# A change to a kernel

A Trainium2 kernel in raw Bass. Each change is traced through the code before it is run; then its result is given, and at the end why.

## The inputs

The reference program's inputs, by name, type and shape:

~~~text
x: float32 [8, 100, 256]
ctx_1024: float32 [8, 361, 256]
L0_attn_Win_f: float32 [1024, 256]
L0_attn_convw_f: float32 [512, 4]
L0_attn_convb_f: float32 [512]
L0_attn_Wx_f: float32 [80, 512]
L0_attn_Wdt_f: float32 [512, 16]
L0_attn_bdt_f: float32 [512]
L0_attn_Alog_f: float32 [512, 32]
L0_attn_Dp_f: float32 [512]
L0_attn_Wout_f: float32 [256, 512]
L0_attn_ln_g_f: float32 [256]
L0_attn_ln_b_f: float32 [256]
L0_attn_Win_b: float32 [1024, 256]
L0_attn_convw_b: float32 [512, 4]
L0_attn_convb_b: float32 [512]
L0_attn_Wx_b: float32 [80, 512]
L0_attn_Wdt_b: float32 [512, 16]
L0_attn_bdt_b: float32 [512]
L0_attn_Alog_b: float32 [512, 32]
L0_attn_Dp_b: float32 [512]
L0_attn_Wout_b: float32 [256, 512]
L0_attn_ln_g_b: float32 [256]
L0_attn_ln_b_b: float32 [256]
L0_attn_Wfuse: float32 [256, 512]
L0_attn_bfuse: float32 [256]
L0_xattn_Wv: float32 [256, 256]
L0_xattn_Wk: float32 [256, 256]
L0_xattn_Wq: float32 [256, 256]
L0_xattn_Wo: float32 [256, 256]
L0_xattn_bo: float32 [256]
L0_ffn_Wg: float32 [256, 8]
L0_ffn_W1: float32 [8, 256, 1024]
L0_ffn_b1: float32 [8, 1024]
L0_ffn_W2: float32 [8, 1024, 256]
L0_ffn_b2: float32 [8, 256]
L0_ffn_Ws1: float32 [256, 1024]
L0_ffn_bs1: float32 [1024]
L0_ffn_Ws2: float32 [1024, 256]
L0_ffn_bs2: float32 [256]
~~~

## The kernel

This version passes the check below. Parts that the changes do not touch are left out, as marked.

~~~python
from contextlib import ExitStack
import numpy as np
import concourse.bass as bass
from concourse import mybir
F32 = mybir.dt.float32
F32R = mybir.dt.float32r
BF16 = mybir.dt.bfloat16
I32 = mybir.dt.int32
U32 = mybir.dt.uint32
ALU = mybir.AluOpType
ACT = mybir.ActivationFunctionType
AX = mybir.AxisListType
P = 128
B, L, D = 8, 100, 256
T = B * L
KD = D // P
DI = 2 * D
CT = DI // P
N = 32
R = D // 16
TAPS = 4
S = 361
# ... lines 23 to 26 left out
HD = D // H
HT = H // KD
F = 1024
FT = F // P
E = 8
EA = E + 1
EPS = 1e-5
SHARED = 0.1
LOG_MAX = 82.0
Q = 2
BQ = B // Q
TQ = T // Q
DIRS = 2
PADS = 4
CP = 2
W = CP * TQ
# ... lines 43 to 50 stand in the diff
SCALED_SLOTS, SB_DECAYS = 2, 2
INFLOW_BANK, DECAY_BANK, ROW_BANK, DTU_BANK = 2, 4, 6, 7
FIRST_DTU_BANKS, B_TOK_BANK = (3, 7), 2
BANK = 512
UNITS = FT * Q
GROUPS = H // 2
STEPS_OF = GROUPS // 2
PICKS = 2
TILES = (PICKS * T - E) // P + E
W1_AT, W2_AT, B1_AT = 0, KD * F, KD * F + FT * D
WP = B1_AT + FT
ID_AT, CW_AT = D, D + 1
RW = CW_AT + EA
W_SLOTS, X_SLOTS = 4, 5
LEVELS = (T - 1) // P + 1
# ... lines 66 to 71 left out
QUAD = 32
PAR = QUAD // HD
VW = 3 * HD
HEAD_CONSTS = 7
MASS_AT, PROJECT_AT, KEYS_AT, VALUES_AT = 1, 2, (3, 4), (5, 6)
QUADS = P // QUAD
FIRST_KEYS, FIRST_VALUES = (0, 1), (4, 5)
CONSTS = 12 + E
TURNS = 4
MIXW, MOEW = 16 * 11, 16 * 2
W1_LOADED = 16 * 2
V_TAP, V_CONVB, V_BDT, V_D, V_ALOG = 0, TAPS, TAPS + 1, TAPS + 2, TAPS + 3
VEC = TAPS + 3 + N
def place(i):
    s, n = divmod(i, N)
# ... lines 87 to 102 stand in the diff
        for d in range(DIRS):
            for k in range(KD):
                jobs.append((("xnT", d, k, q), "v" if d else "a"))
    def channels(name, d, owner):
        for c in range(CT):
            for q in range(Q):
                jobs.append(((name, d, c, q), owner))
    for d in range(DIRS):
        channels("u", d, "a")
    for d in range(DIRS):
        for q in range(Q):
            jobs.append((("x", d, q), "a"))
        channels("dt", d, "a")
# ... lines 116 to 135 left out
JOB = {key: n for n, (key, _) in enumerate(JOBS)}
OWNER = [owner for _, owner in JOBS]
COPIED = [OWNER[:n + 1].count(OWNER[n]) for n in range(len(JOBS))]
def decoder_layer(nc, x, ctxT, winT, wxT, wdtT, woutT, vec, ln_g, ln_b, wfuseT, bfuse,
                  wqT, wkT, wvT, woT, bo, wg, w1, b1, w2, b2, out):
    stack = ExitStack()
    with stack:
        def sb(name, shape, dt=F32, scope=stack):
            return scope.enter_context(nc.sbuf_tensor(name, shape, dt))
        def sem(name):
            return stack.enter_context(nc.semaphore(name))
# ... lines 147 to 162 left out
        row_sel = sb("row_sel", [96, N, P], BF16, scope=mixing)
        wx_sb = [sb(f"wx{d}", [P, CT, R + 2 * N], scope=mixing) for d in range(DIRS)]
# ... lines 165 to 167 left out
        neg_a = [sb(f"neg_a{d}", [P, CT * N], scope=mixing) for d in range(DIRS)]
# ... lines 169 to 172 left out
        xT = sb("xT", [P, 4, T], scope=mixing)
        mixer = ExitStack()
        dt_sb = [sb(f"dt{d}", [P, CT, T], scope=mixer) for d in range(DIRS)]
        dtu = [sb(f"dtu{d}", [P, CT, T], scope=mixer) for d in range(DIRS)]
        u_sb = [sb(f"u{d}", [P, CT, T], scope=mixer) for d in range(DIRS)]
        gate = [sb(f"gate{d}", [P, CT, T], scope=mixer) for d in range(DIRS)]
        b_parts = [sb(f"b_parts{d}", [96, T], BF16, scope=mixer) for d in range(DIRS)]
        early = ExitStack()
        win_sb = [sb(f"win{d}", [P, KD, 2 * DI], scope=early) for d in range(DIRS)]
        u_pad = [sb(f"u_pad{r}", [P, B, L + TAPS - 1], scope=early) for r in range(PADS)]
        part_mid = sb("part_mid", [N, T], BF16, scope=early)
        c_rows = sb("c_rows", [N, T], scope=early)
        early.close()
        xn_flat = xn_tok[:].rearrange("p b d -> p (b d)")
# ... lines 187 to 193 stand in the diff
        slot_size = BQ * CP * P
        scaled = [xT_flat[0:L, r * slot_size:(r + 1) * slot_size].rearrange("l (b c) -> l b c", b=BQ)
                  for r in range(SCALED_SLOTS)]
        b_tok = xT_flat[0:L, SCALED_SLOTS * slot_size:SCALED_SLOTS * slot_size + DIRS * B * N]
# ... lines 198 to 204 stand in the diff
        attn = ExitStack()
        xn2T = sb("xn2T", [P, KD, T], scope=attn)
        q_part = [[sb(f"q_{n}{i}", [P, KD, T], F32R, scope=attn) for n in "hl"] for i in range(PAR)]
        ctx_sb = [sb(f"ctx{r}", [P, KD, S], scope=attn) for r in range(2)]
        ctx_part = [[sb(f"ctx_{n}{r}", [P, KD, SE], F32R, scope=attn) for n in "hl"] for r in range(2)]
        wq_sb, wk_sb, wv_sb, wo_sb = (sb(n, [P, KD, D], scope=attn) for n in ("wq_sb", "wk_sb", "wv_sb", "wo_sb"))
        wk_part, wv_part = ([sb(f"{w}_{n}", [P, KD, D], F32R, scope=attn) for n in "hl"] for w in ("wk", "wv"))
        kT_part = [[sb(f"kT_{n}{r}", [P, KD, SE], F32R, scope=attn) for n in "hl"] for r in range(2)]
        v_sb = [sb(f"v{r}", [P, KT, H // PAR, VW], scope=attn) for r in range(2)]
        probs = [sb(f"probs{r}", [L, 2, KT * P], scope=attn) for r in range(2)]
        probsT = [[sb(f"probsT{r}{j}", [P, KT * L], scope=attn) for j in range(QUADS)] for r in range(2)]
        neg_max = sb("neg_max", [L, 2, H], scope=attn)
# ... lines 217 to 225 left out
        xn3T = sb("xn3T", [P, KD, T], scope=moe)
# ... lines 227 to 229 left out
        before = sb("before", [L, L], scope=moe)
# ... lines 231 to 242 left out
        shared_sum = sb("shared_sum", [P, KD, T], scope=moe)
        hidden = sb("hidden", [P, FT, T], scope=moe)
        cwT = sb("cwT", [EA, T], scope=moe)
        picks = sb("picks", [L, PICKS, B, E], scope=moe)
        route = {n: sb(f"route_{n}", [L, B, E], scope=moe)
                 for n in ("shifted", "exp", "prob", "tie", "rest", "both", "kept", "slot")}
# ... lines 249 to 261 left out
        rows_by_slot = nc.dram_tensor("rows_by_slot", [TILES * P, RW], F32, kind="Internal").ap()
        sums = nc.dram_tensor("sums", [T + P, D], F32, kind="Internal").ap()
# ... lines 264 to 297 left out
        rows_ready = sem("rows_ready")
# ... lines 299 to 308 left out
        pad_zeroed = sem("pad_zeroed")
        conv_ready = sem("conv_ready")
        u_ready = sem("u_ready")
        log_ready = sem("log_ready")
        dt_ready = sem("dt_ready")
        dtu_ready = sem("dtu_ready")
        log_a_ready = sem("log_a_ready")
        rate_ready = sem("rate_ready")
        neg_a_ready = sem("neg_a_ready")
        diag_ready = sem("diag_ready")
        parts_ready = sem("parts_ready")
        decay_zeroed = sem("decay_zeroed")
# ... lines 321 to 328 stand in the diff
        dtu_tok_ready = sem("dtu_tok_ready")
        b_tok_turned = sem("b_tok_turned")
        b_tok_ready = sem("b_tok_ready")
        scaled_ready = sem("scaled_ready")
        inflow_turned = sem("inflow_turned")
        inflow_ready = sem("inflow_ready")
        scan_done = sem("scan_done")
        product_ready = sem("product_ready")
        y_summed = sem("y_summed")
        last_half = sem("last_half")
        y_gated = sem("y_gated")
        probs_zeroed = sem("probs_zeroed")
# ... lines 341 to 382 left out
        def chunk(q):
            return slice(q * TQ, (q + 1) * TQ)
# ... lines 385 to 404 left out
        def spread(per_token, width):
            return per_token.broadcast_to([L, B, width])
        block = stack.enter_context(nc.Block())
        @block.sync
        def _(sp):
            for q in range(Q):
                half = slice(q * BQ, (q + 1) * BQ)
                sp.dma_start(x_tok[:, half, :], x[half].rearrange("b l d -> l b d")).then_inc(x_in[q], 16)
            for d in range(DIRS):
                sp.dma_start(win_sb[d][:], winT[d].rearrange("(k p) e -> p k e", p=P)).then_inc(win_in[d], 16)
                sp.dma_start(vec_sb[d][:], vec[d]).then_inc(vec_in, 16)
            for d in range(DIRS):
                sp.dma_start(wx_sb[d][:], wxT[d].rearrange("(c p) e -> p c e", p=P)).then_inc(mixw_in, 16)
                sp.dma_start(wdt_sb[d][:], wdtT[d]).then_inc(mixw_in, 16)
                sp.dma_start(wout_sb[d][:], woutT[d].rearrange("(c p) e -> p c e", p=P)).then_inc(mixw_in, 16)
            sp.dma_start(wfuse_sb[:], wfuseT.rearrange("(k p) e -> p k e", p=P)).then_inc(mixw_in, 16)
            sp.dma_start(lng_sb[:], ln_g).then_inc(mixw_in, 16)
            sp.dma_start(lnb_sb[:], ln_b).then_inc(mixw_in, 16)
# ... lines 423 to 452 stand in the diff
            for b in range(2):
                sp.dma_start(ctx_sb[b][:], ctxT[b].rearrange("(k p) s -> p k s", p=P)).then_inc(ctx_in[b], 16)
            def load_first(to, e, signal):
                at = bass.ds(e, 1)
                sp.dma_start(to[:, W1_AT:W2_AT].rearrange("p (k f) -> p k f", k=KD),
                             w1[at].rearrange("e (k p) f -> p (e k) f", p=P)).then_inc(signal, 16)
                sp.dma_start(to[:, B1_AT:WP], b1[at].rearrange("e p f -> p (e f)")).then_inc(signal, 16)
            def load_second(to, e, signal):
                sp.dma_start(to[:, W2_AT:B1_AT].rearrange("p (f d) -> p f d", f=FT),
                             w2[bass.ds(e, 1)].rearrange("e (f p) d -> p (e f) d", p=P)).then_inc(signal, 16)
            job_copied(sp, ("fuse", B // 2 - 1))
            load_first(w_shared, E, shared_in)
# ... lines 465 to 468 left out
            sp.dma_start(rows_by_slot.rearrange("(k p) w -> p k w", p=P),
                         blank_rows[:].unsqueeze(1).broadcast_to([P, TILES, RW])).then_inc(blanks_stored, 16)
            sp.dma_start(sums[T:T + P], blank_rows[:, 0:D]).then_inc(blanks_stored, 16)
# ... lines 472 to 476 left out
            def load_weights(k):
                r, turn = k % W_SLOTS, k - W_SLOTS + 1
                e = sp.value_load(expert_of[0:1, k:k + 1], min_val=0, max_val=E - 1)
                if turn > 0:
                    sp.wait_ge(tile_silu, FT * turn)
                load_first(w_tile[r], e, w1_in[r])
                if turn > 0:
                    sp.wait_ge(tile_done, turn)
# ... lines 485 to 505 left out
            sp.dma_start(out.rearrange("b l d -> (b l) d"), sums[0:T]).then_inc(out_stored, 16)
            sp.wait_ge(out_stored, 16)
        @block.gpsimd
        def _(pool):
# ... lines 510 to 533 left out
            fill(row_sel[:], 0.0)
            for part in range(3):
                where(row_sel[:], ALU.not_equal, 1.0, -part * N, [[-1, N], [0, P]], 1)
            assert made == CONSTS
            nc.gpsimd.tensor_tensor(x_tok[:], x_tok[:], bias_tok[:, 0:1, :].broadcast_to([L, B, D]), ALU.add
                                    ).then_inc(bias_added, 1)
            for d in range(DIRS):
                for c in range(CT):
                    g = d * CT + c
                    pool.wait_ge(soft_ready, g + 1)
                    nc.gpsimd.tensor_tensor(dt_sb[d][:, c, :], dt_sb[d][:, c, :], dtu[d][:, c, :], ALU.add
                                            ).then_inc(dt_ready, 1)
                    pool.wait_ge(dt_ready, g + 1)
# ... lines 547 to 562 stand in the diff
                st = states[i % RING][:].rearrange("p (c t) -> p c t", c=CP)
                nc.gpsimd.tensor_tensor(st, st, c_row[i % C_SLOTS][:].unsqueeze(1).broadcast_to([P, CP, TQ]),
# ... lines 565 to 572 stand in the diff
            pool.wait_ge(scan_done, STEPS)
            st = states[last % RING][:, 0:TQ]
            nc.gpsimd.tensor_tensor(st, st, c_row[last % C_SLOTS][:], ALU.mult).then_inc(product_ready, 1)
            def split_into(part, raw, done, count):
                high, low = part
                nc.gpsimd.tensor_tensor(high, raw, one[:].unsqueeze(2).broadcast_to(raw.shape), ALU.mult
                                        ).then_inc(done, 1)
                pool.wait_ge(done, count + 1)
                nc.gpsimd.tensor_tensor(low, raw, high.bitcast(F32), ALU.subtract).then_inc(done, 1)
            def split_context(b, r, loads):
                pool.wait_ge(ctx_in[r], 16 * loads)
                if not isinstance(b, int) or b >= 2:
                    pool.wait_ge(v_done, 2 * b - 2)
                split_into([part[:, :, 0:S] for part in ctx_part[r]], ctx_sb[r][:], ctx_split, 2 * b)
# ... lines 587 to 590 left out
            for n, (part, raw) in enumerate(((wk_part, wk_sb), (wv_part, wv_sb))):
                split_into([t[:] for t in part], raw[:], kv_split, 2 * n)
            for r in range(2):
                for part in ctx_part[r]:
                    nc.gpsimd.memset(part[:, :, S:].bitcast(F32), 0.0).then_inc(kv_split, 1)
# ... lines 596 to 600 left out
            nc.gpsimd.tensor_tensor(x_tok[:], x_tok[:], bias_tok[:, 1:2, :].broadcast_to([L, B, D]), ALU.add
# ... lines 602 to 609 left out
            constant(nc.gpsimd.iota(blank_rows[:, ID_AT:ID_AT + 1].bitcast(I32), [[0, 1]], base=T,
# ... lines 611 to 628 left out
            constant(nc.gpsimd.tensor_tensor(shared_out, shared_out, share[:].broadcast_to([P, FT * D]), ALU.mult))
# ... lines 630 to 654 left out
        def _(act):
# ... lines 656 to 663 left out
            for q in range(Q):
                for k in range(KD):
                    copy_out(("xnT", 0, k, q), xT[:, k, chunk(q)], bank(("xnT", 0, k, q))[:, 0:TQ])
            act.wait_ge(pad_zeroed, PADS)
            act.wait_ge(vec_in, 16 * DIRS)
            def copy_u(d, c):
                if d * CT + c >= PADS:
                    act.wait_ge(conv_ready, d * CT + c - PADS + 1)
                for q in range(Q):
                    key = ("u", d, c, q)
                    job_result(act, key)
                    nc.scalar.activation(u_sb[d][:, c, chunk(q)], bank(key)[:, 0:TQ], ACT.Identity,
                                         scale=vec_sb[d][:, c, V_TAP + TAPS - 1:V_TAP + TAPS],
                                         bias=vec_sb[d][:, c, V_CONVB:V_CONVB + 1]).then_inc(conv_opened, 1)
                    copy_out(key, u_pad[(d * CT + c) % PADS][:, q * BQ:(q + 1) * BQ, TAPS - 1:],
                             seqs(bank(key)[:, 0:TQ]))
            def silu_u(d, c):
                act.wait_ge(conv_ready, d * CT + c + 1)
                nc.scalar.activation(u_sb[d][:, c, :], u_sb[d][:, c, :], ACT.Silu).then_inc(u_ready, 1)
# ... lines 683 to 689 stand in the diff
                    nc.scalar.activation(rank_sb[:, chunk(q)], bank(key)[2 * N:2 * N + R, 0:TQ], ACT.Copy
                                         ).then_inc(rank_ready, 1)
                    nc.scalar.activation(b_rows[:, chunk(q)], bank(key)[0:N, 0:TQ], ACT.Copy).then_inc(rows_ready, 1)
                    copy_out(key, c_rows[:, chunk(q)], bank(key)[N:2 * N, 0:TQ])
            def softplus_parts(d, c):
                nonlocal steps
                v, e = gate[d][:, c, :], dtu[d][:, c, :]
                for q in range(Q):
                    copy_out(("dt", d, c, q), v[:, chunk(q)], bank(("dt", d, c, q))[:, 0:TQ], ACT.Identity,
                             bias=vec_sb[d][:, c, V_BDT:V_BDT + 1])
                job_copied(act, ("dt", d, c, Q - 1))
                nc.scalar.activation(e, v, ACT.Abs).then_inc(act_step, 1)
# ... lines 702 to 706 left out
            def gates(d):
                for c in range(CT):
                    act.wait_ge(soft_ready, d * CT + c + 1)
                    for q in range(Q):
                        copy_out(("z", d, c, q), gate[d][:, c, chunk(q)], bank(("z", d, c, q))[:, 0:TQ], ACT.Silu)
# ... lines 712 to 735 left out
            def scale_tokens(i):
                d, q, _, n = place(i)
                turn, s = TURNED_STEPS[i] - 1, i // N
                act.wait_ge(dtu_tok_ready, 2 * (s + 1))
                if turn >= SCALED_SLOTS:
                    act.wait_ge(inflow_turned, turn - SCALED_SLOTS + 1)
                for b in range(BQ):
                    at = (d * B + q * BQ + b) * N + n
                    ins = nc.scalar.activation(scaled[turn % SCALED_SLOTS][:, b, :], dtu_tok[s % 2][:, b, :],
                                               ACT.Identity, scale=b_tok[:, at:at + 1])
                ins.then_inc(scaled_ready, 1)
            def exponents(i, to, signal):
                d, q, cp, n = place(i)
                for j in range(CP):
                    c = cp * CP + j
                    nc.scalar.activation(
                        seqs(to[:, j * TQ:(j + 1) * TQ])[:, :, 1:],
# ... lines 753 to 759 stand in the diff
                turn = TURNED_STEPS[i] - 1
                if turn >= SB_DECAYS:
                    act.wait_ge(scan_done, i - TURN_EVERY * SB_DECAYS + 1)
                exponents(i, sb_decay[turn % SB_DECAYS], sb_decay_ready)
            act.wait_ge(b_tok_turned, 1)
            nc.scalar.activation(b_tok, ps[0:L, B_TOK_BANK, 0:DIRS * B * N], ACT.Copy).then_inc(b_tok_ready, 1)
            for h in range(2):
                copy_dtu(0, h, FIRST_DTU_BANKS[h])
            act.wait_ge(b_tok_ready, 1)
            scale_tokens(0)
            act.wait_ge(decay_zeroed, 1 + SB_DECAYS)
            act.wait_ge(dt_ready, DIRS * CT)
# ... lines 772 to 776 left out
            for i in range(1, STEPS, 2):
                if i > 1:
                    bank_decays(i)
                if i + 3 < STEPS:
                    scale_tokens(i + 3)
                    sb_decays(i + 3)
                s, n = divmod(i, N)
# ... lines 784 to 793 left out
            def copy_mixed(d, k, q):
                j, key = d * KD + k, ("mixT", d, k, q)
                copy_out(key, xT[:, j, chunk(q)], bank(key)[:, 0:TQ], ACT.Identity,
# ... lines 797 to 800 left out
            def high_queries(m, q):
                job_result(act, ("qT", m, q))
                for i in range(PAR):
                    ins = nc.scalar.activation(q_part[i][0][:, m, chunk(q)], bank(("qT", m, q))[:, 0:TQ],
# ... lines 805 to 808 left out
            for k in range(KD):
                copy_out(("xn2T", k, 0), xn2T[:, k, chunk(0)], bank(("xn2T", k, 0))[:, 0:TQ])
# ... lines 811 to 849 left out
            for q in range(Q):
                for k in range(KD):
                    copy_out(("xn3T", k, q), xn3T[:, k, chunk(q)], bank(("xn3T", k, q))[:, 0:TQ])
            act.wait_ge(shared_in, W1_LOADED + 16)
            for u in range(UNITS):
                q, ft = divmod(u, FT)
                act.wait_ge(hid_ready, u + 1)
                nc.scalar.activation(hidden[:, ft, chunk(q)], ps[:, u % 2, 0:TQ], ACT.Silu,
# ... lines 858 to 861 left out
                if u == ROWS_AT:
                    act.wait_ge(cwT_done, 1)
                    for q in range(Q):
                        nc.scalar.activation(cwT[:, chunk(q)], ps[0:EA, ROW_BANKS[q], 0:TQ], ACT.Copy
                                             ).then_inc(cwT_ready, 1)
            for q in range(Q):
                act.wait_ge(shared_done, q + 1)
                nc.scalar.activation(shared_sum[:, 1, chunk(q)], ps[:, 4 + 2 * q + 1, 0:TQ], ACT.Copy
# ... lines 870 to 880 left out
        def _(pe):
            def turned(key, src, how):
                job_bank_free(pe, key)
                q = key[-1]
                for b in range(BQ):
                    to = bank(key)[:, b * L:(b + 1) * L]
                    if how is order[0]:
                        mm = nc.tensor.transpose(to, src(q * BQ + b), how)
                    else:
                        mm = nc.tensor.matmul(to, src(q * BQ + b), how, start=True, stop=True)
                mm.then_inc(job_done, 1)
            def product(key, rows, cols, pairs):
                job_bank_free(pe, key)
                for n, (lhsT, rhs) in enumerate(pairs):
                    mm = nc.tensor.matmul(bank(key)[0:rows, 0:cols], lhsT, rhs, start=(n == 0),
# ... lines 896 to 905 left out
            def three(to, w, x, first, last):
                for n, (i, j) in enumerate(((0, 0), (0, 1), (1, 0))):
                    mm = nc.tensor.matmul(to, w[i], x[j], start=(first and n == 0), stop=(last and n == 2))
# ... lines 909 to 916 left out
            def in_product(name, half, d):
                for c in range(CT):
                    for q in range(Q):
                        product((name, d, c, q), P, TQ, [
                            (win_sb[d][:, k, half * DI + c * P:half * DI + (c + 1) * P],
                             xT[:, d * KD + k, chunk(q)]) for k in range(KD)])
# ... lines 923 to 929 left out
            for d in range(DIRS):
                pe.wait_ge(u_ready, (d + 1) * CT)
                for q in range(Q):
                    product(("x", d, q), 2 * N + R, TQ, [
                        (wx_sb[d][:, c, :], u_sb[d][:, c, chunk(q)]) for c in range(CT)])
                pe.wait_ge(rank_ready, Q * (d + 1))
                for c in range(CT):
                    for q in range(Q):
                        product(("dt", d, c, q), P, TQ, [(wdt_sb[d][:, tile(c)], rank_sb[:, chunk(q)])])
                in_product("z", 1, d)
            pe.wait_ge(consts, CONSTS)
            for key, _ in JOBS[JOB[("z", DIRS - 1, CT - 1, Q - 1)] - 7:][:8]:
# ... lines 942 to 944 left out
            def b_row_bank(i):
                d, q, _, n = place(i)
                turn = DVE_STEPS[i] - 1
                if turn >= 1:
                    pe.wait_ge(inflow_ready, turn)
                nc.tensor.matmul(ps[:, ROW_BANK, 0:TQ], row_sel[:, n, :], b_parts[d][:, chunk(q)],
                                 start=True, stop=True).then_inc(b_bank_ready, 1)
            def turn_dtu(s, h, at=DTU_BANK):
                d, q, cp, _ = place(s * N)
                if s == 0:
                    pe.wait_ge(dtu_ready, CP)
                else:
                    pe.wait_ge(dtu_tok_ready, 2 * s + h)
                for j in range(2):
                    b = q * BQ + 2 * h + j
                    for k in range(CP):
                        mm = nc.tensor.transpose(ps[0:L, at, (j * CP + k) * P:(j * CP + k + 1) * P],
                                                 dtu[d][:, cp * CP + k, b * L:(b + 1) * L], ident[:])
                mm.then_inc(dtu_turned, 1)
            def turn_b():
                for d in range(DIRS):
                    for b in range(B):
                        mm = nc.tensor.matmul(ps[0:L, B_TOK_BANK, (d * B + b) * N:(d * B + b + 1) * N],
                                              b_parts[d][:, b * L:(b + 1) * L], row_sel[:, :, 0], start=True,
                                              stop=True)
                mm.then_inc(b_tok_turned, 1)
            def turn_inflow(i):
                turn = TURNED_STEPS[i] - 1
                pe.wait_ge(scaled_ready, turn + 1)
                if i >= TURN_EVERY:
                    pe.wait_ge(scan_done, i - TURN_EVERY + 1)
                for j in range(CP):
                    for b in range(BQ):
                        mm = nc.tensor.transpose(turned_inflow[:, j * TQ + b * L:j * TQ + (b + 1) * L],
                                                 scaled[turn % SCALED_SLOTS][:, b, tile(j)], ident[0:L, 0:L])
                mm.then_inc(inflow_turned, 1)
            def open_segment(s):
                d, q, cp, _ = place(s * N)
                if s:
                    pe.wait_ge(y_gated, s)
                for j in range(CP):
                    c = cp * CP + j
                    nc.tensor.matmul(ps[:, j, 0:TQ], diag_d[d][:, c, :], u_sb[d][:, c, chunk(q)], start=True,
                                     stop=False, skip_group_check=True)
            def sum_state(i):
                if i < STEPS - 1:
                    pe.wait_ge(product_ready, i + 1)
                for j in range(CP):
                    if i == STEPS - 1:
                        pe.wait_ge((product_ready, last_half)[j], (STEPS, 1)[j])
                    mm = nc.tensor.matmul(ps[:, j, 0:TQ], ident[:], states[i % RING][:, j * TQ:(j + 1) * TQ],
                                          start=False, stop=(i % N == N - 1), skip_group_check=True)
                mm.then_inc(y_summed, 1)
# ... lines 998 to 1002 left out
            for i in range(STEPS + SUM_LAG):
                if i + 2 < STEPS and on_dve(i + 2):
                    b_row_bank(i + 2)
                if i + 1 < STEPS and turned_in(i + 1):
                    turn_inflow(i + 1)
                s, n = divmod(i, N)
# ... lines 1009 to 1011 left out
                if behind >= 0:
                    if behind % N == 0:
                        open_segment(behind // N)
# ... lines 1015 to 1035 left out
            def queries(q):
                for k in range(KD):
                    job_copied(pe, ("xn2T", k, q))
                for m in range(KD):
                    product(("qT", m, q), P, TQ, [(wq_sb[:, k, tile(m)], xn2T[:, k, chunk(q)]) for k in range(KD)])
            def keys(b, r, m, at=KEY_BANK):
# ... lines 1042 to 1047 left out
                for k in range(KD):
                    mm = three(ps[:, at, 0:SE], [part[:, k, tile(m)] for part in wk_part],
                               [part[:, k, :] for part in ctx_part[r]], k == 0, k == KD - 1)
                mm.then_inc(k_done, 1)
            def values(b, r, part, at=KEY_BANK):
                if at == KEY_BANK:
                    if part == 0:
                        pe.wait_ge(k_copied, 2 * b + KD)
                    else:
                        pe.wait_ge(v_copied, 2 * b + part)
                for kt in ((0, 1), (2,))[part]:
                    size = P if kt < KT - 1 else SL
                    for k in range(KD):
                        mm = three(ps[0:size, at, kt % 2 * D:(kt % 2 + 1) * D],
                                   [part[:, k, kt * P:kt * P + size] for part in ctx_part[r]],
                                   [part[:, k, :] for part in wv_part], k == 0, k == KD - 1)
                mm.then_inc(v_done, 1)
            def scores(b, r, g):
# ... lines 1066 to 1070 left out
                for n, (hi, lo) in enumerate(((0, 0), (0, 1), (1, 0))):
                    for i in range(2):
                        _, j, par = head_at(2 * g + i)
                        rows = slice(j * QUAD, (j + 1) * QUAD)
                        mm = nc.tensor.matmul(ps[0:L, g % 2 * 2 + i, 0:SE],
                                              q_part[par][hi][rows, m, b * L:(b + 1) * L],
                                              kT_part[r][lo][rows, m, :], start=(n == 0), stop=(n == 2))
# ... lines 1078 to 1147 left out
            for part in range(2):
                values(0, 0, part, FIRST_VALUES[part])
# ... lines 1150 to 1172 left out
            def ranks():
# ... lines 1174 to 1178 left out
                for b in range(B - 1):
                    after = B - 1 - b
                    nc.tensor.matmul(ps[0:L, RANK_BANK, (b + 1) * E:B * E].rearrange("l (b e) -> l b e", e=E),
                                     ones[:, 0:L], both[:, b:b + 1, :].broadcast_to([L, after, E]),
# ... lines 1183 to 1194 left out
            def shared_first(u):
# ... lines 1196 to 1201 left out
                for k in range(KD):
                    mm = nc.tensor.matmul(ps[:, u % 2, 0:TQ],
                                          w_shared[:, W1_AT + k * F + ft * P:W1_AT + k * F + (ft + 1) * P],
                                          xn3T[:, k, chunk(q)], start=(k == 0), stop=(k == KD - 1))
                mm.then_inc(hid_ready, 1)
            def shared_second(u):
                q, ft = divmod(u, FT)
                pe.wait_ge(silu_done, u + 1)
                for m in range(KD):
                    nc.tensor.matmul(ps[:, 4 + 2 * q + m, 0:TQ],
                                     w_shared[:, W2_AT + ft * D + m * P:W2_AT + ft * D + (m + 1) * P],
                                     hidden[:, ft, chunk(q)], start=(ft == 0), stop=False)
# ... lines 1214 to 1228 left out
            for q in range(Q):
                for m in range(KD):
                    mm = nc.tensor.matmul(ps[:, 4 + 2 * q + m, 0:TQ], b2_sb[:, tile(m)], cwT[:, chunk(q)],
# ... lines 1232 to 1288 left out
        def _(dve):
# ... lines 1290 to 1300 left out
            def layer_norm(at, pairs):
# ... lines 1302 to 1304 left out
                for j, (src, _) in enumerate(pairs):
# ... lines 1306 to 1314 left out
                for j, (src, dst) in enumerate(pairs):
                    nc.vector.tensor_scalar(dst, src, moments[:, at + j, 0:1], rstd[:, at + j:at + j + 1],
                                            ALU.subtract, ALU.mult).then_inc(xn_ready, 1)
            def norm_x(q, to=xn_tok):
                layer_norm(q * BQ, [(x_tok[:, b, :], to[:, b, 0:D]) for b in range(q * BQ, (q + 1) * BQ)])
# ... lines 1320 to 1327 left out
            for q in range(Q):
                for k in range(KD):
                    copy_out(("xnT", 1, k, q), xT[:, KD + k, chunk(q)], bank(("xnT", 1, k, q))[:, 0:TQ])
# ... lines 1331 to 1334 left out
            for d in range(DIRS):
                for c in range(CT):
                    ins = nc.vector.tensor_scalar(diag_d[d][:, c, :], ident[:], vec_sb[d][:, c, V_D:V_D + 1], None,
                                                  ALU.mult)
# ... lines 1339 to 1343 left out
            for d in range(DIRS):
                for c in range(CT):
# ... lines 1346 to 1349 left out
                    padded, to = u_pad[g % PADS], seqs(u_sb[d][:, c, :])
                    for k in range(TAPS - 1):
                        tap = vec_sb[d][:, c, V_TAP + k:V_TAP + k + 1]
                        ins = nc.vector.scalar_tensor_tensor(to, padded[:, :, k:k + L], tap, to, ALU.mult, ALU.add)
                        if k < TAPS - 2:
                            step(ins)
                    ins.then_inc(conv_ready, 1)
            for d in range(DIRS):
                dve.wait_ge(rate_ready, d + 1)
                nc.vector.tensor_scalar(neg_a[d][:], neg_a[d][:], -1.0, None, ALU.mult
                                        ).then_inc(neg_a_ready, 1)
            def step_size(d, c):
                v, e, l = gate[d][:, c, :], dtu[d][:, c, :], dt_sb[d][:, c, :]
                dve.wait_ge(log_ready, d * CT + c + 1)
# ... lines 1364 to 1372 stand in the diff
                dve.wait_ge(dve_step, steps)
                nc.vector.tensor_tensor(part[2 * N:3 * N, :], rows, part_mid[:], ALU.subtract
                                        ).then_inc(parts_ready, 1)
# ... lines 1376 to 1386 stand in the diff
            def inflow(i):
                d, q, cp, _ = place(i)
                turn = DVE_STEPS[i] - 1
                dve.wait_ge(b_bank_ready, turn + 1)
                if i >= RING:
                    dve.wait_ge(y_summed, i - RING + 1)
                nc.vector.tensor_tensor(states[i % RING][:].rearrange("p (c t) -> p c t", c=CP),
                                        dtu[d][:, cp * CP:(cp + 1) * CP, chunk(q)],
                                        ps[:, ROW_BANK:ROW_BANK + 1, 0:TQ].broadcast_to([P, CP, TQ]), ALU.mult
                                        ).then_inc(inflow_ready, 1)
            def recur(i):
                st = states[i % RING][:]
                if turned_in(i):
                    turn = TURNED_STEPS[i]
                    dve.wait_ge(inflow_turned, turn)
                    dve.wait_ge(sb_decay_ready, CP * turn)
                    if i >= RING:
# ... lines 1404 to 1414 stand in the diff
                d, q, cp, _ = place(s * N)
                pair_of = slice(cp * CP, (cp + 1) * CP)
                dve.wait_ge(y_summed, (s + 1) * N)
                nc.vector.tensor_tensor(u_sb[d][:, pair_of, chunk(q)], ps[:, 0:CP, 0:TQ], gate[d][:, pair_of, chunk(q)],
                                        ALU.mult).then_inc(y_gated, 1)
            dve.wait_ge(dtu_ready, DIRS * CT)
            for i in range(STEPS):
                if i + 1 < STEPS and on_dve(i + 1):
                    inflow(i + 1)
                recur(i)
                s, n = divmod(i, N)
                if s and n == GATE_AT:
                    gated(s - 1)
            last = STEPS - 1
            dve.wait_ge(c_row_in[last % C_SLOTS], 16 * (last // C_SLOTS + 1))
            dve.wait_ge(scan_done, STEPS)
            st = states[last % RING][:, TQ:W]
            nc.vector.tensor_tensor(st, st, c_row[last % C_SLOTS][:], ALU.mult).then_inc(last_half, 1)
# ... lines 1433 to 1439 left out
            for q in range(Q):
                for d in range(DIRS):
                    j, key = d * KD + 1, ("mixT", d, 1, q)
                    job_result(dve, key)
                    nc.vector.tensor_scalar(xT[:, j, chunk(q)], bank(key)[:, 0:TQ], lng_sb[:, j:j + 1],
                                            lnb_sb[:, j:j + 1], ALU.mult, ALU.add).then_inc(copied["v"], 1)
# ... lines 1446 to 1456 left out
            def low_queries(m, q):
                dve.wait_ge(q_high, q * KD + m + 1)
                for i in range(PAR):
                    ins = nc.vector.scalar_tensor_tensor(
                        q_part[i][1][:, m, chunk(q)], bank(("qT", m, q))[:, 0:TQ], par_mask[:, i:i + 1],
                        q_part[i][0][:, m, chunk(q)].bitcast(F32), ALU.mult, ALU.subtract)
# ... lines 1463 to 1470 left out
            def copy_values(b, r, part, at=KEY_BANK):
                dve.wait_ge(v_done, 2 * b + (part + 1))
                size, tiles = ((P, (0, 1)), (SL, (2,)))[part]
                for n, kt in enumerate(tiles):
                    to = v_sb[r][0:size, kt].rearrange("p h (c e) -> p h c e", e=HD)[:, :, 0:VW // HD:2, :]
                    ins = nc.vector.tensor_copy(to, ps[0:size, at, n * D:(n + 1) * D].rearrange(
# ... lines 1477 to 1486 left out
            def invert_mass(b):
# ... lines 1488 to 1492 left out
                for m in range(KD):
                    by_row = inv_mass[:, b % 2, m * HT:(m + 1) * HT].rearrange("l (r j) -> l j r", r=PAR)
                    nc.vector.tensor_copy(inv_rows[:, tile(m)].rearrange("l (j r e) -> l j r e", r=PAR, e=HD),
                                          by_row.unsqueeze(3).broadcast_to([L, QUADS, PAR, HD])
# ... lines 1497 to 1501 left out
            def normalise_heads(b):
                dve.wait_ge(mass_spread, b + 1)
                dve.wait_ge(heads_ready, b + 1)
                nc.vector.tensor_tensor(headsT[:].rearrange("p k t -> p (k t)"), ps[:, KEY_BANK, 0:KD * L],
                                        heads_raw[:].rearrange("p k t -> p (k t)"), ALU.mult
# ... lines 1507 to 1531 left out
            for k in range(KD):
                copy_out(("xn2T", k, 1), xn2T[:, k, chunk(1)], bank(("xn2T", k, 1))[:, 0:TQ])
# ... lines 1534 to 1536 left out
            for part in range(2):
                copy_values(0, 0, part, FIRST_VALUES[part])
# ... lines 1539 to 1551 left out
            prefer_all = prefer[:].unsqueeze(1).broadcast_to([L, B, E])
# ... lines 1553 to 1557 left out
            def probabilities():
# ... lines 1559 to 1561 left out
                step(nc.vector.tensor_tensor(rt["prob"][:], rt["exp"][:], spread(tk["inv"][:], E), ALU.mult))
            def largest(src, top, pick, chosen):
                step(nc.vector.tensor_reduce(top[:, :, 0], src, AX.X, ALU.max))
                step(nc.vector.tensor_tensor(rt["tie"][:], src, spread(top[:], E), ALU.is_equal))
                step(nc.vector.tensor_tensor(rt["tie"][:], rt["tie"][:], prefer_all, ALU.mult))
                step(nc.vector.tensor_reduce(pick[:, :, 0], rt["tie"][:], AX.X, ALU.max))
                step(nc.vector.tensor_tensor(chosen, rt["tie"][:], spread(pick[:], E), ALU.is_equal))
            def second_largest():
                step(nc.vector.scalar_tensor_tensor(rt["rest"][:], picks[:, 0], -4.0, rt["prob"][:],
                                                    ALU.mult, ALU.add))
                largest(rt["rest"][:], tk["top2"], tk["pick2"], picks[:, 1])
                nc.vector.tensor_tensor(rt["both"][:], picks[:, 0], picks[:, 1], ALU.add).then_inc(both_ready, 1)
            def weights():
                dve.wait_ge(both_ready, 1)
                step(nc.vector.tensor_tensor(rt["kept"][:], rt["both"][:], rt["prob"][:], ALU.mult))
# ... lines 1577 to 1579 left out
                nc.vector.tensor_tensor(rows_src[:, :, CW_AT:CW_AT + E], rt["kept"][:], spread(tk["inv_den"][:], E),
                                        ALU.mult).then_inc(cw_ready, 1)
            def slots():
                dve.wait_ge(ranks_ready, 1)
                counts = ps[:, RANK_BANK, B * E:B * E + E]
                step(nc.vector.tensor_tensor(over[:], counts.unsqueeze(2).broadcast_to([P, E, LEVELS]),
                                             level[:].unsqueeze(1).broadcast_to([P, E, LEVELS]), ALU.is_gt))
                step(nc.vector.tensor_reduce(tiles_of[:], over[:], AX.X, ALU.add))
                step(nc.vector.tensor_tensor(prefix[:], tiles_of[:].unsqueeze(1).broadcast_to([P, E, E]), up_to[:],
                                             ALU.mult))
# ... lines 1590 to 1592 left out
                step(nc.vector.scalar_tensor_tensor(rt["slot"][:],
                                                    first_tile[0:L, :].unsqueeze(1).broadcast_to([L, B, E]), float(P),
                                                    ranks, ALU.mult, ALU.add))
                step(nc.vector.tensor_tensor(
                    slot_of[:].rearrange("l j b e -> l j (b e)"), picks[:].rearrange("l j b e -> l j (b e)"),
                    rt["slot"][:].rearrange("l b e -> l (b e)").unsqueeze(1).broadcast_to([L, PICKS, B * E]),
                    ALU.mult))
                step(nc.vector.tensor_reduce(slot_sum[:], slot_of[:].rearrange("l j b e -> l (j b) e"), AX.X, ALU.add))
                nc.vector.tensor_copy(slot_idx[:], slot_sum[:]).then_inc(slots_ready, 1)
            def experts():
                numbers = tile_no[:].unsqueeze(2).broadcast_to([P, TILES, E])
                step(nc.vector.tensor_tensor(ended[:], numbers, end_tile[:].unsqueeze(1).broadcast_to([P, TILES, E]),
# ... lines 1605 to 1608 left out
                step(nc.vector.tensor_tensor(begun[:], numbers, first_tile[:].unsqueeze(1).broadcast_to([P, TILES, E]),
# ... lines 1610 to 1624 left out
            for q in range(Q):
                dve.wait_ge(shared_done, q + 1)
                nc.vector.tensor_copy(shared_sum[:, 0, chunk(q)], ps[:, 4 + 2 * q, 0:TQ]).then_inc(shared_copied[0], 1)
# ... lines 1628 to 1633 left out
            def weigh_tile(k):
                dve.wait_ge(rows_in[k % X_SLOTS], 16 * (k // X_SLOTS + 1))
                step(nc.vector.tensor_tensor(weighed[k % 2][:], x_tile[k % X_SLOTS][:, CW_AT:CW_AT + E],
                                             owns[:, k, :], ALU.mult))
# ... lines 1638 to 1641 left out
                nc.vector.tensor_scalar(y_tile[k % 2][:], ps[:, 6 + k % 2, 0:D], weight[k % 2][:], None, ALU.mult
# ... lines 1643 to 1652 left out
def _laid_out(inputs):
    a = {k: np.asarray(v) for k, v in inputs.items()}
    def per_channel(*columns):
        rows = np.concatenate([c.reshape(DI, -1) for c in columns], axis=1)
        return rows.reshape(CT, P, -1).transpose(1, 0, 2)
    def both(make):
        return np.stack([make(lambda name: a[f"L0_attn_{name}_{s}"]) for s in "fb"])
    def per_feature(name):
        return both(lambda w: w(name)).reshape(DIRS * KD, P).T
    def with_shared(routed, shared):
        return np.concatenate([a[f"L0_ffn_{routed}"], a[f"L0_ffn_{shared}"][None]])
    arrays = {
        "x": a["x"],
        "ctxT": a["ctx_1024"].transpose(0, 2, 1),
        "winT": both(lambda w: w("Win").T),
        "wxT": both(lambda w: np.roll(w("Wx").T, -R, axis=1)),
        "wdtT": both(lambda w: w("Wdt").T),
        "woutT": both(lambda w: w("Wout").T),
# ... lines 1671 to 1673 left out
        "wfuseT": a["L0_attn_Wfuse"].T,
        "bfuse": a["L0_attn_bfuse"],
        "wqT": a["L0_xattn_Wq"].T,
        "wkT": a["L0_xattn_Wk"].T,
        "wvT": a["L0_xattn_Wv"].T,
        "woT": a["L0_xattn_Wo"].T,
# ... lines 1680 to 1687 left out
def kernel(**inputs):
# ... lines 1689 to 1692 left out
    aps = {k: nc.dram_tensor(f"in_{k}", v.shape, mybir.dt.from_np(v.dtype), kind="ExternalInput").ap()
           for k, v in arrays.items()}
    out = nc.dram_tensor("out_x", _OUT, F32, kind="ExternalOutput").ap()
# ... lines 1696 to 1698 left out
~~~

## The check

Each version is built for the chip and then run in the instruction-level simulator with its race detector on. The run must end, and the outputs must be finite and agree with the reference within bounds. A version can fail by a data race, a semaphore race, a deadlock, NaN or inf, wrong values, a read of memory that it has not written, or a refusal by the build. The simulator fills memory that was never written with NaN and refuses most reads of bytes that still belong to an earlier tile.

## Change 1, to the kernel above

~~~diff
--- before.py
+++ after.py
@@ -43,8 +43,7 @@
 RING = 8
 SEG = DIRS * Q * (CT // CP)
 STEPS = SEG * N
-C_SLOTS, B_SLOTS = 4, 1
-POOL_EVERY, POOL_AT = 8, 7
+C_SLOTS = 4
 SUM_LAG, GATE_AT = 5, 5
 TURNED_AT, TURN_EVERY = 0, 2
 TURN_DTU_AT, COPY_DTU_AT = (9, 15), (11, 17)
@@ -87,16 +86,13 @@
     d, rest = divmod(s, Q * (CT // CP))
     q, cp = divmod(rest, CT // CP)
     return d, q, cp, n
-def on_pool(i):
-    return i % POOL_EVERY == POOL_AT
 def turned_in(i):
     return i % TURN_EVERY == TURNED_AT
 def on_dve(i):
-    return not turned_in(i) and not on_pool(i)
+    return not turned_in(i)
 def counts_of(kind):
     return [sum(kind(j) for j in range(i + 1)) for i in range(STEPS)]
-POOL_STEPS, DVE_STEPS, TURNED_STEPS = counts_of(on_pool), counts_of(on_dve), counts_of(turned_in)
-BANK_STEPS = [i + 1 - TURNED_STEPS[i] for i in range(STEPS)]
+DVE_STEPS, TURNED_STEPS = counts_of(on_dve), counts_of(turned_in)
 def bank_jobs():
     jobs = []
     for q in range(Q):
@@ -187,7 +183,6 @@
         rank_sb, b_rows = xn_flat[0:R, 0:T], xn_flat[0:N, T:2 * T]
         states = [sb(f"states{r}", [P, W], scope=mixer) for r in range(RING)]
         c_row = [sb(f"c_row{r}", [P, TQ], scope=mixer) for r in range(C_SLOTS)]
-        b_row = [sb(f"b_row{r}", [P, TQ], scope=mixer) for r in range(B_SLOTS)]
         sb_decay = [sb(f"sb_decay{r}", [P, W], scope=mixer) for r in range(SB_DECAYS)]
         dtu_tok = [xn_tok[:, r * BQ:(r + 1) * BQ, :] for r in range(2)]
         xT_flat = xT[:].rearrange("p k t -> p (k t)")
@@ -198,7 +193,7 @@
         ps_flat = ps[:].rearrange("p b k -> p (b k)")
         decay = ps_flat[:, DECAY_BANK * BANK:DECAY_BANK * BANK + W]
         turned_inflow = ps_flat[:, (INFLOW_BANK + 1) * BANK - TQ:(INFLOW_BANK + 1) * BANK - TQ + W]
-        rows_dram = [nc.dram_tensor(f"rows{d}", [2, N, T], F32, kind="Internal").ap() for d in range(DIRS)]
+        rows_dram = [nc.dram_tensor(f"rows{d}", [N, T], F32, kind="Internal").ap() for d in range(DIRS)]
         mixer.close()
         late = ExitStack()
         mix_tok = [sb(f"mix_tok{d}", [L, B, D], scope=late) for d in range(DIRS)]
@@ -321,8 +316,6 @@
         b_bank_ready = sem("b_bank_ready")
         rows_stored = sem("rows_stored")
         c_row_in = [sem(f"c_row_in{r}") for r in range(C_SLOTS)]
-        b_row_in = [sem(f"b_row_in{r}") for r in range(B_SLOTS)]
-        pool_inflow_ready = sem("pool_inflow_ready")
         decay_ready = sem("decay_ready")
         sb_decay_ready = sem("sb_decay_ready")
         dtu_turned = sem("dtu_turned")
@@ -423,30 +416,20 @@
             sp.dma_start(bias_tok[:, 0, :], bfuse.partition_broadcast(L)).then_inc(mixw_in, 16)
             sp.dma_start(bias_tok[:, 1, :], bo.partition_broadcast(L)).then_inc(mixw_in, 16)
             for d in range(DIRS):
-                sp.wait_ge(rows_ready, Q * (d + 1))
-                sp.dma_start(rows_dram[d][0], b_rows).then_inc(rows_stored, 16)
                 job_copied(sp, ("x", d, Q - 1))
-                sp.dma_start(rows_dram[d][1], c_rows[:]).then_inc(rows_stored, 16)
-            def load_row(to, signal, which, i):
+                sp.dma_start(rows_dram[d], c_rows[:]).then_inc(rows_stored, 16)
+            def load_c_row(i):
                 d, q, _, n = place(i)
-                sp.dma_start(to[:], rows_dram[d][which, n:n + 1, chunk(q)].rearrange("o t -> (o t)")
-                             .partition_broadcast(P)).then_inc(signal, 16)
-            def load_b_row(i):
-                slot = i // POOL_EVERY % B_SLOTS
-                load_row(b_row[slot], b_row_in[slot], 0, i)
+                slot = i % C_SLOTS
+                sp.dma_start(c_row[slot][:], rows_dram[d][n:n + 1, chunk(q)].rearrange("o t -> (o t)")
+                             .partition_broadcast(P)).then_inc(c_row_in[slot], 16)
             sp.wait_ge(parts_ready, DIRS)
             job_result(sp, ("z", DIRS - 1, CT - 1, Q - 1))
-            sp.wait_ge(rows_stored, 16 * 2 * DIRS)
-            load_b_row(POOL_AT)
+            sp.wait_ge(rows_stored, 16 * DIRS)
             for i in range(STEPS):
                 if i >= C_SLOTS:
                     sp.wait_ge(product_ready, i - C_SLOTS + 1)
-                load_row(c_row[i % C_SLOTS], c_row_in[i % C_SLOTS], 1, i)
-                ahead = i + POOL_EVERY
-                if on_pool(ahead) and ahead < STEPS:
-                    if ahead // POOL_EVERY >= B_SLOTS:
-                        sp.wait_ge(pool_inflow_ready, ahead // POOL_EVERY - B_SLOTS + 1)
-                    load_b_row(ahead)
+                load_c_row(i)
             job_result(sp, ("mix", DIRS - 1, B // 2 - 1))
             for w_dram, w_sbuf in ((wqT, wq_sb), (wkT, wk_sb), (wvT, wv_sb), (woT, wo_sb)):
                 sp.dma_start(w_sbuf[:], w_dram.rearrange("(k p) e -> p k e", p=P)).then_inc(attnw_in, 16)
@@ -547,16 +530,6 @@
                     pool.wait_ge(u_ready, g + 1)
                     nc.gpsimd.tensor_tensor(dtu[d][:, c, :], dt_sb[d][:, c, :], u_sb[d][:, c, :], ALU.mult
                                             ).then_inc(dtu_ready, 1)
-            def pool_inflow(i):
-                d, q, cp, _ = place(i)
-                turn = i // POOL_EVERY
-                pool.wait_ge(b_row_in[turn % B_SLOTS], 16 * (turn // B_SLOTS + 1))
-                if i >= RING:
-                    pool.wait_ge(y_summed, i - RING + 1)
-                nc.gpsimd.tensor_tensor(states[i % RING][:].rearrange("p (c t) -> p c t", c=CP),
-                                        dtu[d][:, cp * CP:(cp + 1) * CP, chunk(q)],
-                                        b_row[turn % B_SLOTS][:].unsqueeze(1).broadcast_to([P, CP, TQ]), ALU.mult
-                                        ).then_inc(pool_inflow_ready, 1)
             def state_times_c(i):
                 pool.wait_ge(c_row_in[i % C_SLOTS], 16 * (i // C_SLOTS + 1))
                 pool.wait_ge(scan_done, i + 1)
@@ -565,8 +538,6 @@
                                         ALU.mult).then_inc(product_ready, 1)
             pool.wait_ge(dtu_ready, DIRS * CT)
             for i in range(STEPS - 1):
-                if on_pool(i + 2) and i + 2 < STEPS:
-                    pool_inflow(i + 2)
                 state_times_c(i)
             last = STEPS - 1
             pool.wait_ge(c_row_in[last % C_SLOTS], 16 * (last // C_SLOTS + 1))
@@ -683,7 +654,7 @@
             def copy_x(d):
                 if d:
                     act.wait_ge(parts_ready, d)
-                    act.wait_ge(rows_stored, 16 * 2 * d)
+                    act.wait_ge(rows_stored, 16 * d)
                 for q in range(Q):
                     key = ("x", d, q)
                     job_result(act, key)
@@ -753,7 +724,7 @@
                         seqs(dt_sb[d][:, c, chunk(q)])[:, :, 1:],
                         ACT.Exp, scale=neg_a[d][:, c * N + n:c * N + n + 1]).then_inc(signal, 1)
             def bank_decays(i):
-                if BANK_STEPS[i] > 1:
+                if DVE_STEPS[i] > 1:
                     act.wait_ge(scan_done, i - TURN_EVERY + 1)
                 exponents(i, decay, decay_ready)
             def sb_decays(i):
@@ -1364,9 +1335,8 @@
                 step(nc.vector.scalar_tensor_tensor(l, v, 0.0, l, ALU.max, ALU.add))
                 step(nc.vector.tensor_scalar(v, e, 1.0, -1.0, ALU.add, ALU.add))
                 nc.vector.tensor_tensor(e, e, v, ALU.subtract).then_inc(soft_ready, 1)
-            def split_rows(rows, part, stored):
+            def split_rows(rows, part):
                 step(nc.vector.tensor_copy(part[0:N, :], rows))
-                dve.wait_ge(rows_stored, 16 * stored)
                 step(nc.vector.tensor_tensor(rows, rows, part[0:N, :], ALU.subtract))
                 step(nc.vector.tensor_copy(part_mid[:], rows))
                 later(nc.vector.tensor_copy(part[N:2 * N, :], part_mid[:]))
@@ -1376,11 +1346,12 @@
             for d in range(DIRS):
                 dve.wait_ge(rows_ready, Q * (d + 1))
                 job_copied(dve, ("x", d, Q - 1))
-                split_rows(b_rows, b_parts[d], 2 * (d + 1))
+                split_rows(b_rows, b_parts[d])
                 for c in range(CT):
                     step_size(d, c)
             for key, _ in JOBS[JOB[("z", DIRS - 1, CT - 1, Q - 1)] - 7:][:8]:
                 job_copied(dve, key)
+            dve.wait_ge(rows_stored, 16 * DIRS)
             for slot in (decay, *(t[:] for t in sb_decay)):
                 nc.vector.memset(seqs(slot)[:, :, 0:1], 0.0).then_inc(decay_zeroed, 1)
             dve.wait_ge(decay_zeroed, 1 + SB_DECAYS)
@@ -1404,11 +1375,8 @@
                         dve.wait_ge(y_summed, i - RING + 1)
                     rates, inflows = sb_decay[(turn - 1) % SB_DECAYS][:], turned_inflow
                 else:
-                    if on_pool(i):
-                        dve.wait_ge(pool_inflow_ready, POOL_STEPS[i])
-                    else:
-                        dve.wait_ge(inflow_ready, DVE_STEPS[i])
-                    dve.wait_ge(decay_ready, CP * BANK_STEPS[i])
+                    dve.wait_ge(inflow_ready, DVE_STEPS[i])
+                    dve.wait_ge(decay_ready, CP * DVE_STEPS[i])
                     rates, inflows = decay, st
                 nc.vector.tensor_tensor_scan(st, rates, inflows, 0.0, ALU.mult, ALU.add).then_inc(scan_done, 1)
             def gated(s):
~~~

### Trace

1. The diff, in order.
- Constants: `B_SLOTS`, `POOL_EVERY`, `POOL_AT` go; `C_SLOTS = 4` stays.
- `on_pool` goes, `on_dve(i)` becomes `not turned_in(i)`, `BANK_STEPS` and `POOL_STEPS` go.
- SBUF: `b_row` goes, so `sb_decay` moves down by 1600 bytes. DRAM: `rows_dram[d]` shrinks to [N, T].
- Semaphores `b_row_in` and `pool_inflow_ready` go.
- SP: the store of `b_rows` and `load_b_row` go; `load_c_row` replaces `load_row`; the final wait on `rows_stored` is 32.
- GpSimd: `pool_inflow` goes.
- ACT: `copy_x` waits for `16 * d`; `bank_decays` uses `DVE_STEPS`.
- DVE: `split_rows` loses its wait, a `rows_stored` wait of 32 comes before the memsets, and `recur` uses `DVE_STEPS` for both counts.

2. Counts. TURN_EVERY = 2, so even steps are turned and odd steps are `on_dve`. SEG = 2·2·2 = 8 and STEPS = 256. Old `BANK_STEPS[i]` = i + 1 − TURNED_STEPS[i] is the number of odd steps up to i, which is the new `DVE_STEPS[i]`: 1 at i=1, 4 at i=7, 128 at i=255. So `decay_ready` waits keep their values. `bank_decays(i)` waits `scan_done` ≥ i − 1, meaning recur(i−2), the previous user of `decay`. No change there.

3. Is every odd step's inflow now produced? DVE runs `if i + 1 < STEPS and on_dve(i + 1): inflow(i + 1)`. Trip 0 gives inflow(1), trip 6 gives inflow(7) (formerly Pool), trip 254 gives inflow(255) (formerly Pool). recur(7) waits `inflow_ready` ≥ 4: inflows 1, 3, 5, 7. recur(255) waits 128. No inflow lies between inflow(i) and recur(i) for odd i, so the count is exact.

4. Is every B row produced? PE runs `if i + 2 < STEPS and on_dve(i + 2): b_row_bank(i + 2)`: trip 1 gives row 3, trip 5 gives row 7, trip 253 gives row 255. Row 1 must come from the prologue (lines 998 to 1002, left out), and step 1 was a DVE step before as well. inflow(7) waits `b_bank_ready` ≥ 4, the fourth row.

5. Can PE overwrite bank 6 while DVE reads it? The Trainium skill's PSUM page warns that a PE write against a VectorE read in one bank is an error. b_row_bank(7) has turn 3 and waits `inflow_ready` ≥ 3, which is inflow(5) complete. b_row_bank(255) has turn 127 and waits for inflow(253). The reverse order is closed by `b_bank_ready`. Each increment is attached to the matmul or the tensor op, so it marks completion.

6. Does the one row bank make a cycle? PE trip i (odd) needs inflow(i), issued in DVE trip i−1 before recur(i−1). inflow(i) needs `y_summed` ≥ i−7, so sum_state(i−8), which PE issues at trip i−3 with SUM_LAG 5. Middle: inflow(15) needs sum_state(7), at PE trip 12; b_row_bank(15) is at PE trip 13, and needs inflow(13), which needs sum_state(5) at trip 10. All earlier.

7. The segment boundary, s=1. PE trip 37 does b_row_bank(39), needing inflow(37) from DVE trip 36; then turn_inflow(38), needing `scan_done` ≥ 37, which is recur(36); then open_segment(1), needing `y_gated` ≥ 1. DVE trip 37 runs recur(37), whose row came at PE trip 35, then gated(0), needing `y_summed` ≥ 32, which is sum_state(31) at PE trip 36. inflow(39) comes at DVE trip 38, after gated(0), and needs `y_summed` ≥ 32. Next inflow(41), trip 40, needs sum_state(33) at PE trip 38, after open_segment. No cycle.

8. State slots. inflow(15) writes `states[7]`. Earlier accesses to it: inflow(7), scan(7), Pool product(7), PE sum_state(7). `y_summed` ≥ 8 covers the PE read, and the PE read waited on `product_ready` ≥ 8. Pool now has only `state_times_c`, with `scan_done` and `c_row_in` waits before every product; its lost `y_summed` wait guarded only its own inflow write. `dtu` was written by Pool, and DVE waits `dtu_ready` ≥ 4 tiles × … = DIRS·CT = 8 before the loop.

9. `split_rows` without its wait. Why was it there? `tensor_tensor(rows, rows, part[0:N, :], ALU.subtract)` overwrites `b_rows` while the old DMA could still read it. That DMA is gone, so DVE is the only reader. ACT's second write of `b_rows` waits `parts_ready` ≥ 1, raised by the last DVE read of direction 0. Closed.

10. `c_rows` reuse. ACT writes it for d=1 after `rows_stored` ≥ 16, with only the d=0 store issued by then: the d=1 store needs `job_copied(sp, ("x", 1, 1))`, which follows that ACT wait. The DMA page says a shared semaphore with two DMAs in flight can pass early; here the second cannot start until the first has reached 16. So 16 and 32 are both unambiguous.

11. The address shift. Offsets from the start of `early`: win_sb 2 × 8192 = 16384; u_pad 4 × 3296 ends at 29568; part_mid ends at 31168; c_rows 31168 to 34368. After close, states end at 25600, c_row at 32000, sb_decay[0] is 32000 to 35200. So `c_rows` lies under c_row[3] and sb_decay[0]. Could a memset or a load hit it while the d=1 store reads? The old guard was inside `split_rows` (64 by d=1). The memset is now behind `dve.wait_ge(rows_stored, 16 * DIRS)`. ACT's exponents into sb_decay sit behind `decay_zeroed` ≥ 3, which inherits that wait. c_row loads sit behind SP's own `rows_stored` ≥ 32. States start with DVE, after the same wait. Closed for all the printed writers.

12. `part_mid` lies under c_row[2] and c_row[3]. SP waits `parts_ready` ≥ 2, raised by the subtract that reads `part_mid`; the other read of it is the `later` copy, whose wait stands partly in left-out lines that the diff leaves as they were. u_pad and win_sb are guarded by SP's `job_result` of the last z job and DVE's `job_copied` waits, unchanged.

13. ACT's `dtu_tok` aliases `b_rows` in `xn_tok`. ACT writes it after `b_tok_turned`, which reads `b_parts`; the DMA reader that would have needed a further wait is gone.

14. Does DVE's new wait hang? 32 needs SP's second store, which needs ACT's copy_x(1), which needs `parts_ready` ≥ 1 from DVE's d=0 pass, earlier in DVE's queue. SP's queue ahead of it holds only loads and the first store. It completes.

15. DRAM indexing. `rows_dram[d][n:n + 1, chunk(q)]` has shape [1, 400], flattened and broadcast to 128 partitions: same bytes per row as before. The store is [32, 800] from `c_rows[:]`, matching [N, T].

16. Values. Steps 7, 15, …, 255 now take B through three bf16 parts summed by `row_sel` in fp32, as the other odd steps do; three 8-bit pieces keep nearly full fp32 precision. The new operands are one PSUM tensor input and one SBUF input on VectorE, within the rule of at most one tensor from PSUM.

17. The tail. The last bank-6 read is now inflow(255) rather than inflow(253). sum_state(255) waits `product_ready` ≥ 256 and `last_half`, both behind `scan_done` ≥ 256, hence behind inflow(255). PE work after the loop is ordered behind it, and behind the last reads of `b_parts` and `dtu`.

18. Weighing. No fault found. The riskiest accesses are the memset and exponents on sb_decay[0] over `c_rows`, closed by the added `dve.wait_ge(rows_stored, 16 * DIRS)`, and the denser use of bank 6, closed by `pe.wait_ge(inflow_ready, turn)`. Remaining doubt lies in left-out lines. The forecast is a pass.

Verdict before the run: it passes the check (chance of passing: 92 in 100).

### Result

The version passed the check. It also gave the right result on a Trainium2 chip.

## Why change 1 passed

A near version failed with a data race:

~~~text
RaceCondition: Single-core race (core 0)
WRITE(sb_decay0) without proper synchronization with prior op READ(c_rows) that updates rows_stored to 32, but this WRITE only waited on rows_stored >= 16. The prior op is SDMA packets on HWDGE queue of SP (qSPDynamicHW) engines 0,1,2,3,4,5,6,7,8,9,10,11,12,13,14,15 (#18 on engine 0).
Prior Instruction I-72 :  SP DMACopy wait:S[copied_by_act]>=40 out=[dt.float32@rows1_set:[[800, 32], [1, 800]]] in=[dt.float32@c_rows_set:[[800, 32], [1, 800]]] queue=qSPDynamicHW mode=Copy oob_is_err=True cce_op=AluOpType.bypass single_packet=False ant_dge_precooked=True  update:S[rows_stored]+=16
[cut]
~~~

From that version to this one:

~~~diff
--- before.py
+++ after.py
@@ -1352,4 +1352,5 @@
             for key, _ in JOBS[JOB[("z", DIRS - 1, CT - 1, Q - 1)] - 7:][:8]:
                 job_copied(dve, key)
+            dve.wait_ge(rows_stored, 16 * DIRS)
             for slot in (decay, *(t[:] for t in sb_decay)):
                 nc.vector.memset(seqs(slot)[:, :, 0:1], 0.0).then_inc(decay_zeroed, 1)
~~~

`early` and the scan buffers share addresses. Counted from their common start, `c_rows` takes bytes 31168 to 34368. With `b_row` gone, `c_row[3]` takes 30400 to 32000 and `sb_decay[0]` 32000 to 35200. SP's store of `c_rows` for d=1 is therefore still a reader of bytes that DVE soon clears.

In the kernel before the change, `split_rows` held `dve.wait_ge(rows_stored, 16 * stored)`, which was 64 for d=1 and so covered all four stores. The change removes that wait. It stays right through `dve.wait_ge(rows_stored, 16 * DIRS)`, which asks for 32 ahead of the memsets.

The near version lacks only this line. Its message names READ(c_rows), which brings `rows_stored` to 32, against WRITE(sb_decay0), ordered only behind 16. The writer's instruction is cut off; it is likely the DVE memset. The 16 likely reached DVE through ACT's `act.wait_ge(rows_stored, 16 * d)` in `copy_x(1)`.

ACT's exponents into `sb_decay` follow `decay_zeroed`, so they inherit the 32. The `c_row` loads have SP's own wait of 32.

The deciding rule is in the message: an engine's write over a DMA's source needs proper synchronization with that DMA's read, here through its count of 32. The Trainium skill's DMA page agrees that only the full increment shows completion.

The trace in hindsight. The forecast was right. Step 11 decided it: it laid out the bytes, found `c_rows` under `c_row[3]` and `sb_decay[0]`, and named the added wait that the near version lacks. Recounted: 34368, 32000 to 35200, old wait 64, new wait 32. Steps 2 to 7 also recount correctly. 

Step 12 leans on left-out lines for the `later` copy. Steps 6 and 7 take the lag of 5 from `SUM_LAG`, since the lines setting `behind` are left out. Step 4 leaves row 1 to the left-out prologue, and step 13 does not see what PE waits for before `turn_b`. The passing run settles these doubts for the simulator, and the chip run gave the right result.

To carry over. When a DMA store and the waits on its semaphore are removed, check whether a dropped wait also guarded another store's source bytes, under any later buffer at the same addresses, and recount the full value that the first overwriter must wait for.
